# One feature moved from the one-hot matmul path to the gather path, and the global step schedule rewritten as a per-tile loop

A Trainium2 kernel in raw Bass, reviewed for correctness before it was run.

## The reference

~~~python
import numpy as np
import jax
import jax.numpy as jnp
def _softmax(x, axis=-1):
    return jax.nn.softmax(x, axis=axis)
def _gelu(x):
    return jax.nn.gelu(x, approximate=True)
def _silu(x):
    return jax.nn.silu(x)
def _sigmoid(x):
    return jax.nn.sigmoid(x)
def _layernorm(x, axis=-1, eps=1e-05):
    m = jnp.mean(x, axis=axis, keepdims=True)
    v = jnp.var(x, axis=axis, keepdims=True)
    return (x - m) / jnp.sqrt(v + eps)
def _scatter_add(tgt, idx, src, axis=0):
    return tgt.at[idx].add(src)
def _segment_sum(src, seg, n):
    return jax.ops.segment_sum(src, seg, n)
kernel_name = 'mk_dlrm_tower_d1_rec_r8_eea472'
def setup_inputs(seed: int=0):
    np.random.seed(seed)
    _w = jnp.asarray
    def _rec_inputs():
        import jax
        import jax.numpy as jnp
        _tk = jax.random.key(seed)
        ids = jnp.stack([jax.random.randint(jax.random.fold_in(_tk, 200 + f), (512,), 0, v, jnp.int32) for f, v in enumerate([125000, 1000, 1000, 1000, 1250, 1000, 12500, 1000, 12500, 1250, 1250, 1250, 12500, 12500, 12500, 12500, 1000, 1250, 1000, 1000, 1000, 12500, 1000, 12500, 1250, 1250])], axis=1)
        tbl_0 = 0.05 * jax.random.normal(jax.random.fold_in(_tk, 500 + 0), (125000, 128), jnp.float32)
        tbl_1 = 0.05 * jax.random.normal(jax.random.fold_in(_tk, 500 + 1), (1000, 128), jnp.float32)
        tbl_2 = 0.05 * jax.random.normal(jax.random.fold_in(_tk, 500 + 2), (1000, 128), jnp.float32)
        tbl_3 = 0.05 * jax.random.normal(jax.random.fold_in(_tk, 500 + 3), (1000, 128), jnp.float32)
        tbl_4 = 0.05 * jax.random.normal(jax.random.fold_in(_tk, 500 + 4), (1250, 128), jnp.float32)
        tbl_5 = 0.05 * jax.random.normal(jax.random.fold_in(_tk, 500 + 5), (1000, 128), jnp.float32)
        tbl_6 = 0.05 * jax.random.normal(jax.random.fold_in(_tk, 500 + 6), (12500, 128), jnp.float32)
        tbl_7 = 0.05 * jax.random.normal(jax.random.fold_in(_tk, 500 + 7), (1000, 128), jnp.float32)
        tbl_8 = 0.05 * jax.random.normal(jax.random.fold_in(_tk, 500 + 8), (12500, 128), jnp.float32)
        tbl_9 = 0.05 * jax.random.normal(jax.random.fold_in(_tk, 500 + 9), (1250, 128), jnp.float32)
        tbl_10 = 0.05 * jax.random.normal(jax.random.fold_in(_tk, 500 + 10), (1250, 128), jnp.float32)
        tbl_11 = 0.05 * jax.random.normal(jax.random.fold_in(_tk, 500 + 11), (1250, 128), jnp.float32)
        tbl_12 = 0.05 * jax.random.normal(jax.random.fold_in(_tk, 500 + 12), (12500, 128), jnp.float32)
        tbl_13 = 0.05 * jax.random.normal(jax.random.fold_in(_tk, 500 + 13), (12500, 128), jnp.float32)
        tbl_14 = 0.05 * jax.random.normal(jax.random.fold_in(_tk, 500 + 14), (12500, 128), jnp.float32)
        tbl_15 = 0.05 * jax.random.normal(jax.random.fold_in(_tk, 500 + 15), (12500, 128), jnp.float32)
        tbl_16 = 0.05 * jax.random.normal(jax.random.fold_in(_tk, 500 + 16), (1000, 128), jnp.float32)
        tbl_17 = 0.05 * jax.random.normal(jax.random.fold_in(_tk, 500 + 17), (1250, 128), jnp.float32)
        tbl_18 = 0.05 * jax.random.normal(jax.random.fold_in(_tk, 500 + 18), (1000, 128), jnp.float32)
        tbl_19 = 0.05 * jax.random.normal(jax.random.fold_in(_tk, 500 + 19), (1000, 128), jnp.float32)
        tbl_20 = 0.05 * jax.random.normal(jax.random.fold_in(_tk, 500 + 20), (1000, 128), jnp.float32)
        tbl_21 = 0.05 * jax.random.normal(jax.random.fold_in(_tk, 500 + 21), (12500, 128), jnp.float32)
        tbl_22 = 0.05 * jax.random.normal(jax.random.fold_in(_tk, 500 + 22), (1000, 128), jnp.float32)
        tbl_23 = 0.05 * jax.random.normal(jax.random.fold_in(_tk, 500 + 23), (12500, 128), jnp.float32)
        tbl_24 = 0.05 * jax.random.normal(jax.random.fold_in(_tk, 500 + 24), (1250, 128), jnp.float32)
        tbl_25 = 0.05 * jax.random.normal(jax.random.fold_in(_tk, 500 + 25), (1250, 128), jnp.float32)
        _rk = jax.random.fold_in(_tk, 7)
        r_bottom_output = -0.000520686 + 1.00062 * jax.random.normal(jax.random.fold_in(_rk, 101), (512, 128), jnp.float32)
        W_top1 = 0.0456912 * jax.random.normal(jax.random.fold_in(_tk, 801), (479, 512), jnp.float32)
        W_top2 = 0.0441942 * jax.random.normal(jax.random.fold_in(_tk, 802), (512, 256), jnp.float32)
        W_top3 = 0.0625 * jax.random.normal(jax.random.fold_in(_tk, 803), (256, 1), jnp.float32)
        b_top1 = jnp.zeros((512,), jnp.float32)
        b_top2 = jnp.zeros((256,), jnp.float32)
        return (r_bottom_output, ids, tbl_0, tbl_1, tbl_2, tbl_3, tbl_4, tbl_5, tbl_6, tbl_7, tbl_8, tbl_9, tbl_10, tbl_11, tbl_12, tbl_13, tbl_14, tbl_15, tbl_16, tbl_17, tbl_18, tbl_19, tbl_20, tbl_21, tbl_22, tbl_23, tbl_24, tbl_25, W_top1, b_top1, W_top2, b_top2, W_top3)
    r_bottom_output, ids, tbl_0, tbl_1, tbl_2, tbl_3, tbl_4, tbl_5, tbl_6, tbl_7, tbl_8, tbl_9, tbl_10, tbl_11, tbl_12, tbl_13, tbl_14, tbl_15, tbl_16, tbl_17, tbl_18, tbl_19, tbl_20, tbl_21, tbl_22, tbl_23, tbl_24, tbl_25, W_top1, b_top1, W_top2, b_top2, W_top3 = _rec_inputs()
    def _L0_rec_setup():
        import jax, jax.numpy as jnp
        import numpy as np
        NUM_FEATURES = 27
        _TRIU_I, _TRIU_J = np.triu_indices(NUM_FEATURES, k=1)
        key = jax.random.key(seed)
        k1, k2 = jax.random.split(key)
        bottom_output = jax.random.normal(k1, (2048, 128), dtype=jnp.float32)
        embeddings = jax.random.normal(k2, (2048, 26, 128), dtype=jnp.float32)
        return {'bottom_output': bottom_output, 'embeddings': embeddings}
    _L0_rec_all = _L0_rec_setup()
    _L0_rec_in = {k: v for k, v in _L0_rec_all.items() if k in ()}
    del _L0_rec_all
    return {'r_bottom_output': r_bottom_output, 'ids': ids, 'tbl_0': tbl_0, 'tbl_1': tbl_1, 'tbl_2': tbl_2, 'tbl_3': tbl_3, 'tbl_4': tbl_4, 'tbl_5': tbl_5, 'tbl_6': tbl_6, 'tbl_7': tbl_7, 'tbl_8': tbl_8, 'tbl_9': tbl_9, 'tbl_10': tbl_10, 'tbl_11': tbl_11, 'tbl_12': tbl_12, 'tbl_13': tbl_13, 'tbl_14': tbl_14, 'tbl_15': tbl_15, 'tbl_16': tbl_16, 'tbl_17': tbl_17, 'tbl_18': tbl_18, 'tbl_19': tbl_19, 'tbl_20': tbl_20, 'tbl_21': tbl_21, 'tbl_22': tbl_22, 'tbl_23': tbl_23, 'tbl_24': tbl_24, 'tbl_25': tbl_25, 'W_top1': W_top1, 'b_top1': b_top1, 'W_top2': W_top2, 'b_top2': b_top2, 'W_top3': W_top3}
def reference(r_bottom_output, ids, tbl_0, tbl_1, tbl_2, tbl_3, tbl_4, tbl_5, tbl_6, tbl_7, tbl_8, tbl_9, tbl_10, tbl_11, tbl_12, tbl_13, tbl_14, tbl_15, tbl_16, tbl_17, tbl_18, tbl_19, tbl_20, tbl_21, tbl_22, tbl_23, tbl_24, tbl_25, W_top1, b_top1, W_top2, b_top2, W_top3):
    import jax
    import jax.numpy as jnp
    def _L0_rec_ref(bottom_output, embeddings):
        import jax, jax.numpy as jnp
        import numpy as np
        NUM_FEATURES = 27
        _TRIU_I, _TRIU_J = np.triu_indices(NUM_FEATURES, k=1)
        all_emb = jnp.concatenate([bottom_output[:, None, :], embeddings], axis=1)
        gram = jnp.einsum('bfd,bgd->bfg', all_emb, all_emb)
        return gram[:, _TRIU_I, _TRIU_J]
    e = jnp.stack([tbl_0[ids[:, 0]], tbl_1[ids[:, 1]], tbl_2[ids[:, 2]], tbl_3[ids[:, 3]], tbl_4[ids[:, 4]], tbl_5[ids[:, 5]], tbl_6[ids[:, 6]], tbl_7[ids[:, 7]], tbl_8[ids[:, 8]], tbl_9[ids[:, 9]], tbl_10[ids[:, 10]], tbl_11[ids[:, 11]], tbl_12[ids[:, 12]], tbl_13[ids[:, 13]], tbl_14[ids[:, 14]], tbl_15[ids[:, 15]], tbl_16[ids[:, 16]], tbl_17[ids[:, 17]], tbl_18[ids[:, 18]], tbl_19[ids[:, 19]], tbl_20[ids[:, 20]], tbl_21[ids[:, 21]], tbl_22[ids[:, 22]], tbl_23[ids[:, 23]], tbl_24[ids[:, 24]], tbl_25[ids[:, 25]]], axis=1)
    z = _L0_rec_ref(r_bottom_output, e)
    z = z.reshape(z.shape[0], -1)
    h = jnp.concatenate([z, r_bottom_output], axis=1)
    h = jnp.maximum(h @ W_top1 + b_top1, 0.0)
    h = jnp.maximum(h @ W_top2 + b_top2, 0.0)
    y = h @ W_top3
    return y
_drawn_inputs = setup_inputs
def setup_inputs(seed=0):
    import zlib
    import numpy as np
    out = dict(_drawn_inputs(seed))
    spreads = {'b_top1': (0.0, 0.1), 'b_top2': (0.0, 0.1)}
    factors = {}
    for name, (base, spread) in spreads.items():
        noise = np.random.default_rng([zlib.crc32(name.encode()), seed]).standard_normal(out[name].shape)
        drawn = base * np.exp(spread * noise) if base else spread * noise
        out[name] = jnp.asarray(drawn.astype(out[name].dtype))
    for name, factor in factors.items():
        out[name] = (out[name] * factor).astype(out[name].dtype)
    return out
~~~

## The kernel before

This version passed the check below.

~~~python
import concourse.bass as bass
from concourse import mybir
from contextlib import ExitStack
P = 128
B = 512
T = B // P
D = 128
NF = 27
FP = 32
NJ = 4
Q = P // NJ
HALF = NF // 2 + 1
NBLK = 4
TOP = NF - 1 - HALF
H1, H2 = 512, 256
C1, C2 = H1 // P, H2 // P
ONEHOT = [1, 2, 3, 5, 7, 16, 18]
GATHER = [f for f in range(26) if f not in ONEHOT]
NO = len(ONEHOT)
NG = len(GATHER)
SLOTS = [0] + [f + 1 for f in GATHER] + [f + 1 for f in ONEHOT]
OR = 8
OP = 125
TB = 4
_CUTS = list(range(0, NG, TB)) + [NG, NG + 1]
BATCHES = list(zip(_CUTS[:-1], _CUTS[1:]))
NBT = len(BATCHES)
NBANK = 2
NTBL = 4
GH = 8
NH = Q // GH
def steps():
    hot = [("hot", i) for i in range(NO)]
    turn = [[("turn", t, n) for n in range(NBT)] for t in range(T)]
    gram = [[("gram", t, h) for h in range(NH)] for t in range(T)]
    late = NO - 3
    out = hot[:late]
    left = list(turn[0])
    for x in hot[late:]:
        out += [left.pop(0), left.pop(0), x]
    out += left
    left = list(turn[1])
    for x in gram[0]:
        out += [x, left.pop(0)]
    out += left
    for x, y in zip(gram[1], [("l1", 0), ("l2", 0), ("l3", 0), None]):
        out += [x, y] if y else [x]
    out += [("l1", 1)] + turn[2][:-1] + [("l2", 1)] + turn[2][-1:]
    out += gram[2][:1] + [("l3", 1)] + gram[2][1:]
    out += turn[3][:3] + [("l1", 2)] + turn[3][3:4] + [("l2", 2)] + turn[3][4:5] + [("l3", 2)] + turn[3][5:]
    return out + gram[3] + [("l1", 3), ("l2", 3), ("l3", 3)]
STEPS = steps()
FEATURES = [x for x in STEPS if x[0] in ("hot", "turn")]
TAKERS = ["act" if x[0] == "hot" or x[1] == 0 or x[2] % 2 == 0 else "dve" for x in FEATURES]
def column(s, row):
    c = s if s < row < s + HALF else s + HALF
    return c if row < NF and c < NF and c != row and s < HALF else None
def pair_place():
    places = []
    for a in range(FP // 8):
        for b in range(NBLK):
            for row in range(FP):
                c = column(NBLK * b + a, row)
                if c is not None:
                    i, j = sorted((SLOTS[row], SLOTS[c]))
                    places.append((FP * a + row, b, i * NF - i * (i + 1) // 2 + j - i - 1))
    return places
def tower(nc, bottom, ids, ids_t, tbls, w1p, w1b, b1, w2, b2, w3, out):
    fp32, bf16, fp16, i32 = (mybir.dt.float32, mybir.dt.bfloat16, mybir.dt.float16, mybir.dt.int32)
    ALU = mybir.AluOpType
    ACT = mybir.ActivationFunctionType
    ctx = ExitStack()
    with ctx:
        def sb(name, shape, dt=fp32):
            return ctx.enter_context(nc.sbuf_tensor(name, shape, dt))
        def ps(name, shape):
            return ctx.enter_context(nc.psum_tensor(name, shape, fp32))
        def sem(name):
            return ctx.enter_context(nc.semaphore(name))
        ident = sb("ident", [P, P])
        ids_sb = sb("ids_sb", [P, T, 26], i32)
        emb = sb("emb", [P, T, NG + 1, D])
        embT = sb("embT", [P, T, Q, NJ, FP])
        z_sb = sb("z_sb", [P, 2, 2, NBLK, NJ, Q])
        place_i = sb("place_i", [P, NBLK, NJ, GH], i32)
        place_f = sb("place_f", [P, NBLK, NJ, GH])
        other = sb("other", [P, NBLK, NJ, GH], i32)
        w1p_sb = sb("w1p_sb", [P, NBLK, H1])
        w1b_sb = sb("w1b_sb", [P, H1])
        w2_sb = sb("w2_sb", [P, C1, H2])
        w3_sb = sb("w3_sb", [P, C2])
        b1_sb = sb("b1_sb", [P, C1])
        b2_sb = sb("b2_sb", [P, C2])
        h1_sb = sb("h1_sb", [P, C1, P])
        h2_sb = sb("h2_sb", [P, C2, P])
        y_sb = sb("y_sb", [1, B])
        row_i = sb("row_i", [P, OR], i32)
        row_f = sb("row_f", [P, OR])
        tbl_sb = sb("tbl_sb", [P, NTBL, OR, D])
        rest_sb = sb("rest_sb", [P, 2, OR, D])
        low_sb = sb("low_sb", [P, 2, OR, D], bf16)
        ids_bc = sb("ids_bc", [P, NTBL, B], i32)
        ids_h = sb("ids_h", [P, 2, B], fp16)
        hot = sb("hot", [P, 2, OR, B], bf16)
        feat_ps = [ps(f"feat_ps{i}", [P, TB * P]) for i in range(NBANK)]
        gram_ps = [ps(f"gram_ps{i}", [P, GH, P]) for i in range(2)]
        low_ps = ps("low_ps", [P, 4, P])
        high_ps = ps("high_ps", [P, 4, P])
        h1_ps = [low_ps[:, 0, :], low_ps[:, 1, :], high_ps[:, 0, :], high_ps[:, 1, :]]
        h2_ps = [low_ps[:, 2, :], high_ps[:, 2, :]]
        y_ps = high_ps[0:1, 3, :]
        ids_in = sem("ids_in")
        bottom_in = sem("bottom_in")
        w1_in, w2_in, w3_in, bias_in = sem("w1_in"), sem("w2_in"), sem("w3_in"), sem("bias_in")
        tbl_in = [sem(f"tbl_in{i}") for i in range(NTBL)]
        idbc_in = [sem(f"idbc_in{i}") for i in range(NTBL)]
        gathered = [[sem(f"gathered{t}_{n}") for n in range(NBT)] for t in range(T)]
        const_set = sem("const_set")
        ident_zero = sem("ident_zero")
        place_set = sem("place_set")
        row_ready = sem("row_ready")
        pad_zero = sem("pad_zero")
        idh_ready = sem("idh_ready")
        rest_ready = sem("rest_ready")
        low_ready = sem("low_ready")
        hot_ready = sem("hot_ready")
        z_zero = sem("z_zero")
        place_ready = sem("place_ready")
        other_ready = sem("other_ready")
        z_ready = sem("z_ready")
        feat_done = sem("feat_done")
        feat_out = {"act": sem("feat_out_act"), "dve": sem("feat_out_dve")}
        gram_done = sem("gram_done")
        gram_out = {"act": sem("gram_out_act"), "dve": sem("gram_out_dve")}
        l1_done, l2_done, l3_done = sem("l1_done"), sem("l2_done"), sem("l3_done")
        h1_act, h1_dve, h2_act, h2_dve = sem("h1_act"), sem("h1_dve"), sem("h2_act"), sem("h2_dve")
        y_out = sem("y_out")
        stored = sem("stored")
        block = ctx.enter_context(nc.Block())
        def wait_hot(eng, i):
            eng.wait_ge(feat_done, FEATURES.index(("hot", i)) + 1)
        def wait_taken(eng, u):
            e = TAKERS[u]
            eng.wait_ge(feat_out[e], sum(TAKERS[v] == e for v in range(u + 1)))
        def wait_features(eng, t):
            last = max(FEATURES.index(("turn", t, NBT - 1)), FEATURES.index(("hot", NO - 1)))
            for e in ("act", "dve"):
                eng.wait_ge(feat_out[e], sum(TAKERS[v] == e for v in range(last + 1)))
        def take_feature(eng, copy, x):
            u = FEATURES.index(x)
            eng.wait_ge(feat_done, u + 1)
            bank = feat_ps[u % NBANK]
            if x[0] == "hot":
                src = bank[:].rearrange("p (t j q) -> p t j q", t=T, j=NJ)
                dst = embT[:, :, :, :, NG + 1 + x[1]].rearrange("p t q j -> p t j q")
            else:
                s0, s1 = BATCHES[x[2]]
                src = bank[:, 0:(s1 - s0) * P].rearrange("p (s j q) -> p j q s", s=s1 - s0, j=NJ)
                dst = embT[:, x[1], :, :, s0:s1].rearrange("p q j s -> p j q s")
            copy(dst, src).then_inc(feat_out[TAKERS[u]], 1)
        def take_gram(eng, copy, t, h, quadrants, who):
            n = t * NH + h
            eng.wait_ge(gram_done, n + 1)
            if n == 0:
                eng.wait_ge(z_zero, 1)
            if h == 0 and t >= 2:
                eng.wait_ge(l1_done, 2 * (t - 1))
            for j in quadrants:
                own = gram_ps[n % 2][FP * j:FP * (j + 1), :, FP * j:FP * (j + 1)]\
                    .rearrange("p q (w b a) -> p w b q a", w=2, a=4)
                for a in range(4):
                    nb = sum(NBLK * b + a < HALF for b in range(NBLK))
                    last = copy(z_sb[FP * a:FP * (a + 1), t % 2, :, 0:nb, j, h * GH:(h + 1) * GH],
                                own[:, :, 0:nb, :, a])
            last.then_inc(gram_out[who], 1)
        def merge(dve, t, h):
            n = t * NH + h
            for e in ("act", "dve"):
                dve.wait_ge(gram_out[e], n + 1)
            if n == 0:
                dve.wait_ge(other_ready, 1)
            part = z_sb[:, t % 2, :, :, :, h * GH:(h + 1) * GH]
            for b in range(NBLK):
                last = nc.vector.copy_predicated(part[:, 0, b], other[:, b], part[:, 1, b])
            last.then_inc(z_ready, 1)
        def relu(eng, who, out, src, bias):
            if who == "act":
                return nc.scalar.activation(out, src, ACT.Relu, bias=bias)
            return nc.vector.tensor_scalar(out, src, bias, 0.0, ALU.add, ALU.max)
        def layer1_out(eng, who, t):
            first, done = (0, h1_act) if who == "act" else (2, h1_dve)
            if t == 0:
                eng.wait_ge(bias_in, 32)
            eng.wait_ge(l1_done, 2 * t + 1 + (who == "dve"))
            for c in (first, first + 1):
                last = relu(eng, who, h1_sb[:, c, :], h1_ps[c], b1_sb[:, c:c + 1])
            last.then_inc(done, 1)
        def layer2_out(eng, who, t):
            m, done = (0, h2_act) if who == "act" else (1, h2_dve)
            eng.wait_ge(l2_done, 2 * t + 1 + m)
            relu(eng, who, h2_sb[:, m, :], h2_ps[m], b2_sb[:, m:m + 1]).then_inc(done, 1)
        @block.sync
        def _(sp):
            def load_table(i):
                if i >= NTBL:
                    wait_hot(sp, i - NTBL)
                sp.dma_start(ids_bc[:, i % NTBL, :], ids_t[ONEHOT[i]:ONEHOT[i] + 1, :].to_broadcast([P, B]))\
                  .then_inc(idbc_in[i % NTBL], 16)
                sp.dma_start(tbl_sb[0:OP, i % NTBL, :, :],
                             tbls[ONEHOT[i]].rearrange("(p r) d -> p r d", r=OR)).then_inc(tbl_in[i % NTBL], 16)
            load_table(0)
            load_table(1)
            sp.dma_start(emb[:, :, 0, :], bottom.rearrange("(t p) d -> p t d", p=P)).then_inc(bottom_in, 16)
            load_table(2)
            load_table(3)
            sp.dma_start(w1p_sb[:], w1p).then_inc(w1_in, 16)
            sp.dma_start(w1b_sb[:], w1b).then_inc(w1_in, 16)
            sp.dma_start(w2_sb[:], w2.rearrange("(k p) n -> p k n", p=P)).then_inc(w2_in, 16)
            with nc.allow_non_contiguous_dma(reason="a few hundred bias and W_top3 values"):
                sp.dma_start(b1_sb[:], b1.rearrange("(c p) -> p c", p=P)).then_inc(bias_in, 16)
                sp.dma_start(b2_sb[:], b2.rearrange("(c p) -> p c", p=P)).then_inc(bias_in, 16)
                sp.dma_start(w3_sb[:], w3.rearrange("(c p) o -> p (c o)", p=P)).then_inc(w3_in, 16)
            for i in range(NTBL, NO):
                load_table(i)
            sp.wait_ge(y_out, T)
            sp.dma_start(out.rearrange("b o -> o b"), y_sb[:]).then_inc(stored, 16)
            sp.wait_ge(stored, 16)
        @block.gpsimd
        def _(pool):
            pool.memset(ident[:], 0.0).then_inc(ident_zero, 1)
            pool.iota(row_i[:], pattern=[[1, OR]], base=0, channel_multiplier=OR).then_inc(const_set, 1)
            pool.iota(place_i[:], pattern=[[-NBLK, NBLK], [0, NJ], [0, GH]], base=0,
                      channel_multiplier=1).then_inc(place_set, 1)
            pool.wait_ge(ident_zero, 1)
            pool.affine_select(out=ident[:], in_=ident[:], compare_op=ALU.not_equal, fill=1.0, base=0,
                               pattern=[[-1, P]], channel_multiplier=1).then_inc(const_set, 1)
            pool.wait_ge(ids_in, 16)
            for t in range(T):
                for n, (s0, s1) in enumerate(BATCHES):
                    for s in range(max(s0, 1), s1):
                        f = GATHER[s - 1]
                        pool.indirect_dma_start(emb[:, t, s, :], None, tbls[f],
                                                bass.IndirectOffsetOnAxis(ids_sb[:, t, f:f + 1], 0))\
                            .then_inc(gathered[t][n], 16)
        @block.scalar
        def _(act):
            act.dma_start(ids_sb[:], ids.rearrange("(t p) f -> p t f", p=P)).then_inc(ids_in, 16)
            def cast_ids(i):
                act.wait_ge(idbc_in[i % NTBL], 16 * (i // NTBL + 1))
                if i >= 2:
                    act.wait_ge(hot_ready, OR * (i - 1))
                nc.scalar.copy(ids_h[0:OP, i % 2, :], ids_bc[0:OP, i % NTBL, :]).then_inc(idh_ready, 1)
            cast_ids(0)
            for x in STEPS:
                if x[0] == "hot" and x[1] + 1 < NO:
                    cast_ids(x[1] + 1)
                if x in FEATURES and TAKERS[FEATURES.index(x)] == "act":
                    take_feature(act, nc.scalar.copy, x)
                elif x[0] == "gram":
                    take_gram(act, nc.scalar.copy, x[1], x[2], (2, 3), "act")
                elif x[0] == "l1":
                    layer1_out(act, "act", x[1])
                elif x[0] == "l2":
                    layer2_out(act, "act", x[1])
                elif x[0] == "l3":
                    t = x[1]
                    act.wait_ge(l3_done, t + 1)
                    nc.scalar.copy(y_sb[0:1, t * P:(t + 1) * P], y_ps).then_inc(y_out, 1)
        @block.vector
        def _(dve):
            nc.vector.memset(z_sb[:].rearrange("p u w b j q -> p (u w b j q)"), 0.0).then_inc(z_zero, 1)
            dve.wait_ge(const_set, 2)
            nc.vector.tensor_copy(row_f[:], row_i[:]).then_inc(row_ready, 1)
            dve.wait_ge(row_ready, 1)
            for i in range(NO):
                b, a = i % 2, i % NTBL
                upper = tbl_sb[0:OP, a].bitcast(bf16).rearrange("p r (d w) -> p r d w", w=2)[:, :, :, 1]
                middle = rest_sb[0:OP, b].bitcast(bf16).rearrange("p r (d w) -> p r d w", w=2)[:, :, :, 1]
                dve.wait_ge(idh_ready, i + 1)
                if i >= 2:
                    wait_hot(dve, i - 2)
                for r in range(OR):
                    nc.vector.tensor_scalar(hot[0:OP, b, r, :], ids_h[0:OP, b, :], row_f[0:OP, r:r + 1],
                                            None, ALU.is_equal).then_inc(hot_ready, 1)
                dve.wait_ge(tbl_in[a], 16 * (i // NTBL + 1))
                nc.vector.tensor_tensor(rest_sb[0:OP, b], tbl_sb[0:OP, a], upper, ALU.subtract)\
                    .then_inc(rest_ready, 1)
                dve.wait_ge(rest_ready, i + 1)
                nc.vector.tensor_tensor(low_sb[0:OP, b], rest_sb[0:OP, b], middle, ALU.subtract)\
                    .then_inc(low_ready, 1)
                if i == 1:
                    nc.vector.memset(embT[:, :, :, :, NF:FP].rearrange("p t q j s -> p (t q j) s"), 0.0)\
                        .then_inc(pad_zero, 1)
                if i == 2:
                    dve.wait_ge(place_set, 1)
                    for a in range(4):
                        nc.vector.tensor_scalar(place_f[FP * a:FP * (a + 1)], place_i[FP * a:FP * (a + 1)],
                                                float(-FP * a - a - HALF // 2), None, ALU.add)\
                            .then_inc(place_ready, 1)
                    dve.wait_ge(place_ready, 4)
                    nc.vector.tensor_tensor(place_f[:], place_f[:], place_f[:], ALU.mult).then_inc(place_ready, 1)
                    dve.wait_ge(place_ready, 5)
                    nc.vector.tensor_scalar(other[:], place_f[:], float((HALF // 2 - 1) ** 2) + 0.5, None,
                                            ALU.is_gt).then_inc(other_ready, 1)
            for x in STEPS:
                if x in FEATURES and TAKERS[FEATURES.index(x)] == "dve":
                    take_feature(dve, nc.vector.tensor_copy, x)
                elif x[0] == "gram":
                    t = x[1]
                    take_gram(dve, nc.vector.tensor_copy, t, x[2], (0, 1), "dve")
                    merge(dve, t, x[2])
                elif x[0] == "l1":
                    layer1_out(dve, "dve", x[1])
                elif x[0] == "l2":
                    layer2_out(dve, "dve", x[1])
        @block.tensor
        def _(pe):
            def hot_table(i):
                b, a, u = i % 2, i % NTBL, FEATURES.index(("hot", i))
                upper = tbl_sb[0:OP, a].bitcast(bf16).rearrange("p r (d w) -> p r d w", w=2)[:, :, :, 1]
                middle = rest_sb[0:OP, b].bitcast(bf16).rearrange("p r (d w) -> p r d w", w=2)[:, :, :, 1]
                pe.wait_ge(tbl_in[a], 16 * (i // NTBL + 1))
                if u >= NBANK:
                    wait_taken(pe, u - NBANK)
                for r in range(OR):
                    pe.wait_ge(hot_ready, OR * i + r + 1)
                    nc.tensor.matmul(feat_ps[u % NBANK][:], upper[:, r, :], hot[0:OP, b, r, :],
                                     start=(r == 0), stop=False)
                pe.wait_ge(rest_ready, i + 1)
                for r in range(OR):
                    nc.tensor.matmul(feat_ps[u % NBANK][:], middle[:, r, :], hot[0:OP, b, r, :],
                                     start=False, stop=False)
                pe.wait_ge(low_ready, i + 1)
                for r in range(OR):
                    last = nc.tensor.matmul(feat_ps[u % NBANK][:], low_sb[0:OP, b, r, :], hot[0:OP, b, r, :],
                                            start=False, stop=(r == OR - 1))
                last.then_inc(feat_done, 1)
            def transposes(t, n):
                s0, s1 = BATCHES[n]
                u = FEATURES.index(("turn", t, n))
                if n == 0 and t == 0:
                    pe.wait_ge(bottom_in, 16)
                    pe.wait_ge(const_set, 2)
                pe.wait_ge(gathered[t][n], 16 * (s1 - max(s0, 1)))
                wait_taken(pe, u - NBANK)
                for s in range(s0, s1):
                    last = nc.tensor.transpose(feat_ps[u % NBANK][:, (s - s0) * P:(s - s0 + 1) * P],
                                               emb[:, t, s, :], ident[:])
                last.then_inc(feat_done, 1)
            def gram(t, h):
                if h == 0:
                    wait_features(pe, t)
                    if t == 0:
                        pe.wait_ge(pad_zero, 1)
                n = t * NH + h
                if n >= 2:
                    for who in ("act", "dve"):
                        pe.wait_ge(gram_out[who], n - 1)
                for g in range(GH):
                    q = h * GH + g
                    own = embT[:, t, q, :, :]
                    moving = bass.AP(own.tensor, own.offset, [own.ap[0], [FP, NJ], [HALF, 2], [1, 16]])
                    last = nc.tensor.matmul(
                        gram_ps[n % 2][:, g, :].rearrange("p (j w s) -> p j w s", j=NJ, w=2),
                        own.rearrange("p j s -> p (j s)"), moving, start=True, stop=True)
                last.then_inc(gram_done, 1)
            def layer1(t):
                if t == 0:
                    pe.wait_ge(w1_in, 32)
                else:
                    pe.wait_ge(y_out, t)
                for c in range(C1):
                    nc.tensor.matmul(h1_ps[c].rearrange("p (j q) -> p j q", j=NJ),
                                     w1b_sb[:, c * P:(c + 1) * P],
                                     embT[:, t, :, :, 0].rearrange("p q j -> p j q"),
                                     start=(c % 2 == 0), stop=False, skip_group_check=True)
                pe.wait_ge(z_ready, NH * (t + 1))
                for c in range(C1):
                    for b in range(NBLK):
                        rows = P if NBLK * b + 3 < HALF else FP * (HALF - NBLK * b)
                        last = nc.tensor.matmul(h1_ps[c], w1p_sb[0:rows, b, c * P:(c + 1) * P],
                                                z_sb[0:rows, t % 2, 0, b, :, :].rearrange("p j q -> p (j q)"),
                                                start=False, stop=(b == NBLK - 1), skip_group_check=True)
                    if c % 2:
                        last.then_inc(l1_done, 1)
            def layer2(t):
                if t == 0:
                    pe.wait_ge(w2_in, 16)
                pe.wait_ge(h1_act, t + 1)
                for m in range(C2):
                    for c in range(C1):
                        if m == 0 and c == 2:
                            pe.wait_ge(h1_dve, t + 1)
                        last = nc.tensor.matmul(h2_ps[m], w2_sb[:, c, m * P:(m + 1) * P], h1_sb[:, c, :],
                                                start=(c == 0), stop=(c == C1 - 1))
                    last.then_inc(l2_done, 1)
            def layer3(t):
                if t == 0:
                    pe.wait_ge(w3_in, 16)
                pe.wait_ge(h2_act, t + 1)
                pe.wait_ge(h2_dve, t + 1)
                for m in range(C2):
                    last = nc.tensor.matmul(y_ps, w3_sb[:, m:m + 1], h2_sb[:, m, :],
                                            start=(m == 0), stop=(m == C2 - 1))
                last.then_inc(l3_done, 1)
            for x in STEPS:
                if x[0] == "hot":
                    hot_table(x[1])
                elif x[0] == "turn":
                    transposes(x[1], x[2])
                elif x[0] == "gram":
                    gram(x[1], x[2])
                elif x[0] == "l1":
                    layer1(x[1])
                elif x[0] == "l2":
                    layer2(x[1])
                else:
                    layer3(x[1])
_TABLES = [f"tbl_{f}" for f in range(26)]
def kernel(**inputs):
    import numpy as _np
    import concourse.bacc as _bacc
    from concourse import mybir as _mybir
    from concourse.bass_utils import run_bass_kernel_spmd as _run
    nc = _bacc.Bacc("TRN2", target_bir_lowering=False, num_devices=1)
    pairs = NF * (NF - 1) // 2
    w1 = _np.asarray(inputs["W_top1"])
    ids = _np.asarray(inputs["ids"])
    w1_pairs = _np.zeros((P, NBLK, H1), w1.dtype)
    for part, block, row in pair_place():
        w1_pairs[part, block] = w1[row]
    laid = {
        "r_bottom_output": inputs["r_bottom_output"],
        "ids": ids,
        "ids_t": ids.T,
        **{name: inputs[name] for name in _TABLES},
        "w1_pairs": w1_pairs,
        "w1_bottom": w1[pairs:],
        "b_top1": inputs["b_top1"], "W_top2": inputs["W_top2"], "b_top2": inputs["b_top2"],
        "W_top3": inputs["W_top3"],
    }
    arrays, aps = {}, {}
    for name, a in laid.items():
        a = _np.ascontiguousarray(a)
        arrays[f"in_{name}_dram"] = a
        aps[name] = nc.dram_tensor(f"in_{name}_dram", a.shape, _mybir.dt.from_np(a.dtype),
                                   kind="ExternalInput").ap()
    out = nc.dram_tensor("out_0_dram", (B, 1), _mybir.dt.float32, kind="ExternalOutput").ap()
    tower(nc, aps["r_bottom_output"], aps["ids"], aps["ids_t"], [aps[n] for n in _TABLES],
          aps["w1_pairs"], aps["w1_bottom"], aps["b_top1"], aps["W_top2"], aps["b_top2"],
          aps["W_top3"], out)
    r = _run(nc, [arrays], core_ids=[0])
    return r.results[0]["out_0_dram"]
~~~

## The change

The change shortens the list of features looked up by one-hot matmuls from seven to six, so feature 18 is fetched by indirect DMA with the other gathered features. This makes the gathered set exactly 20, which with the bottom output fills five batches of four plus a final batch of one. The hand-interleaved order of table lookups, transposes, Gram blocks and MLP layers is replaced by a compact list per batch tile. Each tile's Gram and layer work is woven between the transposes of the next tile, and all three compute engines walk the same list.

~~~diff
--- before.py
+++ after.py
@@ -13,17 +13,17 @@
 NBLK = 4
 TOP = NF - 1 - HALF
 H1, H2 = 512, 256
 C1, C2 = H1 // P, H2 // P
-ONEHOT = [1, 2, 3, 5, 7, 16, 18]
+ONEHOT = [1, 2, 3, 5, 7, 16]
 GATHER = [f for f in range(26) if f not in ONEHOT]
 NO = len(ONEHOT)
 NG = len(GATHER)
 SLOTS = [0] + [f + 1 for f in GATHER] + [f + 1 for f in ONEHOT]
 OR = 8
 OP = 125
 TB = 4
-_CUTS = list(range(0, NG, TB)) + [NG, NG + 1]
+_CUTS = [*range(0, NG, TB), NG, NG + 1]
 BATCHES = list(zip(_CUTS[:-1], _CUTS[1:]))
 NBT = len(BATCHES)
 NBANK = 2
 NTBL = 4
@@ -31,25 +31,19 @@
 NH = Q // GH
 def steps():
     hot = [("hot", i) for i in range(NO)]
     turn = [[("turn", t, n) for n in range(NBT)] for t in range(T)]
-    gram = [[("gram", t, h) for h in range(NH)] for t in range(T)]
-    late = NO - 3
-    out = hot[:late]
-    left = list(turn[0])
-    for x in hot[late:]:
-        out += [left.pop(0), left.pop(0), x]
-    out += left
-    left = list(turn[1])
-    for x in gram[0]:
-        out += [x, left.pop(0)]
-    out += left
-    for x, y in zip(gram[1], [("l1", 0), ("l2", 0), ("l3", 0), None]):
-        out += [x, y] if y else [x]
-    out += [("l1", 1)] + turn[2][:-1] + [("l2", 1)] + turn[2][-1:]
-    out += gram[2][:1] + [("l3", 1)] + gram[2][1:]
-    out += turn[3][:3] + [("l1", 2)] + turn[3][3:4] + [("l2", 2)] + turn[3][4:5] + [("l3", 2)] + turn[3][5:]
-    return out + gram[3] + [("l1", 3), ("l2", 3), ("l3", 3)]
+    out = hot[:-3] + turn[0][:2] + hot[-3:-2] + turn[0][2:4] + hot[-2:-1] + turn[0][4:] + hot[-1:]
+    for t in range(T - 1):
+        gram = [("gram", t, h) for h in range(NH)]
+        l1, l2, l3 = ([(layer, t)] for layer in ("l1", "l2", "l3"))
+        turns = [[x] for x in turn[t + 1][:4]] + [turn[t + 1][4:]]
+        order = {0: [gram[:1], turns[0], gram[1:3], turns[1], gram[3:], turns[2], l1, turns[3], l2, l3, turns[4]],
+                 1: [gram[:3], turns[0], gram[3:], turns[1], l1, turns[2], l2, l3, turns[3], turns[4]],
+                 2: [gram[:3], turns[0], gram[3:], turns[1], l1, turns[2], l2, l3, turns[3], turns[4]]}[t]
+        out += sum(order, [])
+    t = T - 1
+    return out + [("gram", t, h) for h in range(NH)] + [("l1", t), ("l2", t), ("l3", t)]
 STEPS = steps()
 FEATURES = [x for x in STEPS if x[0] in ("hot", "turn")]
 TAKERS = ["act" if x[0] == "hot" or x[1] == 0 or x[2] % 2 == 0 else "dve" for x in FEATURES]
 def column(s, row):
~~~

## The check

The check is the build for the chip, then a run in the instruction-level simulator with its race detector on. The run must end, and the outputs must be finite and agree with the reference within bounds. The ways it can end:

A. it passes
B. a data race: two accesses to the same memory (SBUF, PSUM or DRAM) that nothing orders, a PSUM bank conflict among them
C. a semaphore race: a wait that different increments can meet, or an increment or clear that is not ordered with a wait and can change what the wait sees
D. deadlock or hang: instructions wait on each other for ever, whether the build finds the cycle, the simulator stops, or the run times out
E. NaN or inf turns up in an output or on the way
F. wrong values: finite, but they differ from the reference by more than the check allows
G. a read of memory that was never written or still holds another tile's data, or an access out of bounds
H. the build refuses the kernel: no space, an operand or instruction that the hardware rules do not allow, or a check of the builder such as low-precision accumulation
I. the chip stops the program with an error

## The review, before the run

**Derived constants.** `NO=6` and `NG=20`. `_CUTS` is 0,4,8,12,16,20,21, so there are six batches of sizes 4,4,4,4,4,1, and `NBT` stays 6. `emb` has 21 slots. One-hot columns `NG + 1 + x[1]` are 21..26, and the pad is 27..31. A batch of four fills 512 fp32, exactly one bank.

`SLOTS`, built from the same `GATHER` and `ONEHOT` as the device layout, drives the host's `pair_place()`, so `w1_pairs` is re-laid to match. The remaining one-hot tables all have 1000 = 125·8 rows, and `tbl_18` has 1000 rows for ids below 1000.

**Memory.** `emb` grows by 2 KiB per partition. Summing every SBUF tensor gives about 194,048 bytes per partition, against roughly 208 KiB usable by the Trainium skill's SBUF page. PSUM is unchanged at 2+4+1+1 = 8 banks.

**Completeness of `steps()`.** The hots come out as 0,1,2, then 3, 4 and 5. `turn[0]` is cut `[:2]`, `[2:4]`, `[4:]`. For t=0 the Gram slices are `[:1]`, `[1:3]`, `[3:]`; for t=1 and t=2 they are `[:3]`, `[3:]`. Every `turns` entry 0..4 and every layer appears once. `FEATURES` has 30 unique items: hot5 at 11, turn1 at 12..17, turn2 at 18..23, turn3 at 24..29.

**Order against waits.** This new order deserves the least trust.
- `wait_features` uses last = 11, 17, 23, 29 for t = 0..3, and each precedes its Gram. At t=0 the DVE count is 0, as it was in the earlier version.
- `layer1(t)` needs `z_ready` of `NH * (t + 1)` and `y_out` of t. All four Gram blocks of t and `l3(t-1)` come earlier in the list.
- `l2` and `l3` are now adjacent. PE stalls on `h2_act` and `h2_dve`, but ACT and DVE need only PE's `l2_done` at that point.
- `take_gram` for t=2 and t=3 waits for `l1_done` of 2 and 4, both earlier in the list.

All engines follow one order, and each wait points to an earlier item or to the producer of the same item.

**DVE preamble.** All six one-hot builds precede DVE's walk. The deepest wait on `feat_done` is `wait_hot(dve, 3)`, which is `feat_done >= 6`. It covers hot0..2, turn0_0, turn0_1 and hot3, all taken by ACT. `cast_ids(5)` runs at item hot4 and needs `hot_ready >= 32` (builds 0..3) and SP's table 5, which waits only for hot1. No cycle.

**Feature banks.** PE writes `feat_ps[u % NBANK]` after `wait_taken(pe, u - NBANK)`. The count is computed from the same `TAKERS`, so a change of parity or taker carries through.

**Gather semaphores.** Each `gathered[t][n]` receives 16 per gather: 48 for n=0, 64 for n=1..4, 16 for n=5. The wait `16 * (s1 - max(s0, 1))` equals the whole total.

**Table slots.** Tables 4 and 5 reuse slots 0 and 1 after hot0 and hot1 finish. PE waited on `rest_ready` and `hot_ready` before that, so the DVE and ACT reads are over.

**Tower banks.** ACT reads `low_ps` while PE fills `high_ps`. Layer 2 waits for `h1_act` before writing the low bank and for `h1_dve` before writing the high one. Layer 3 waits for both h2 outputs, and the next layer 1 waits for `y_out`. This also covers reuse of `h1_sb` and `h2_sb`.

**`z_sb` and `gram_ps`.** Parity reuse of `z_sb` is held by `l1_done`. Gram block n waits for both `gram_out` counters to reach n-1.

**embT.** Transposes of t+1 write a disjoint t range while PE reads t. The moving pattern reaches offset 125 of 128. Pad columns are covered by `pad_zero`.

**Numerics.** Feature 18 now passes through a fp32 gather and transpose, no less exact than the three-way bf16 split.

Chances: A 93, B 2, C 1, D 1.5, E 0.3, F 1, G 0.5, H 0.5, I 0.2.
Forecast: A

## The result

The version passed the check.

## An earlier try

An earlier version of this change was refused by the build:

~~~text
IndexError: slice (Some(0), Some(640), None) for dimension 1 is out of range [0, 512] for [128, 512]
  line 446, in kernel: tower(nc, aps["r_bottom_output"], aps["ids"], aps["ids_t"], [aps[n] for n in _TABLES],
  line 242, in tower: @block.scalar
  line 255, in _: take_feature(act, nc.scalar.copy, x)
  line 155, in take_feature: src = bank[:, 0:(s1 - s0) * P].rearrange("p (s j q) -> p j q s", s=s1 - s0, j=NJ)
~~~

From that version to this one:

~~~diff
--- before.py
+++ after.py
@@ -14,7 +14,7 @@
 TOP = NF - 1 - HALF
 H1, H2 = 512, 256
 C1, C2 = H1 // P, H2 // P
-ONEHOT = [1, 2, 3, 5, 7]
+ONEHOT = [1, 2, 3, 5, 7, 16]
 GATHER = [f for f in range(26) if f not in ONEHOT]
 NO = len(ONEHOT)
 NG = len(GATHER)
@@ -22,7 +22,7 @@
 OR = 8
 OP = 125
 TB = 4
-_CUTS = [*range(0, NG - 1, TB), NG, NG + 1]
+_CUTS = [*range(0, NG, TB), NG, NG + 1]
 BATCHES = list(zip(_CUTS[:-1], _CUTS[1:]))
 NBT = len(BATCHES)
 NBANK = 2
@@ -32,20 +32,17 @@
 def steps():
     hot = [("hot", i) for i in range(NO)]
     turn = [[("turn", t, n) for n in range(NBT)] for t in range(T)]
-    gram = [[("gram", t, h) for h in range(NH)] for t in range(T)]
-    out = list(hot)
-    for n, x in enumerate(turn[0]):
-        out.insert(out.index(hot[min(NO - 1, NO - 3 + n // 2)]) + (n >= 4), x) if n < 6 else out.append(x)
-    left = list(turn[1])
-    for x in gram[0]:
-        out += [x, left.pop(0)]
-    out += left
-    for x, y in zip(gram[1], [("l1", 0), ("l2", 0), ("l3", 0), None]):
-        out += [x, y] if y else [x]
-    out += turn[2][:3] + [("l1", 1)] + turn[2][3:4] + [("l2", 1)] + turn[2][4:]
-    out += gram[2][:1] + [("l3", 1)] + gram[2][1:]
-    out += turn[3][:3] + [("l1", 2)] + turn[3][3:4] + [("l2", 2)] + turn[3][4:5] + [("l3", 2)] + turn[3][5:]
-    return out + gram[3] + [("l1", 3), ("l2", 3), ("l3", 3)]
+    out = hot[:-3] + turn[0][:2] + hot[-3:-2] + turn[0][2:4] + hot[-2:-1] + turn[0][4:] + hot[-1:]
+    for t in range(T - 1):
+        gram = [("gram", t, h) for h in range(NH)]
+        l1, l2, l3 = ([(layer, t)] for layer in ("l1", "l2", "l3"))
+        turns = [[x] for x in turn[t + 1][:4]] + [turn[t + 1][4:]]
+        order = {0: [gram[:1], turns[0], gram[1:3], turns[1], gram[3:], turns[2], l1, turns[3], l2, l3, turns[4]],
+                 1: [gram[:3], turns[0], gram[3:], turns[1], l1, turns[2], l2, l3, turns[3], turns[4]],
+                 2: [gram[:3], turns[0], gram[3:], turns[1], l1, turns[2], l2, l3, turns[3], turns[4]]}[t]
+        out += sum(order, [])
+    t = T - 1
+    return out + [("gram", t, h) for h in range(NH)] + [("l1", t), ("l2", t), ("l3", t)]
 STEPS = steps()
 FEATURES = [x for x in STEPS if x[0] in ("hot", "turn")]
 TAKERS = ["act" if x[0] == "hot" or x[1] == 0 or x[2] % 2 == 0 else "dve" for x in FEATURES]
~~~

## Which parts matter

Each of these was run through the same check:

- the change without its part at lines 17 to 17 (from `ONEHOT = [1, 2, 3, 5, 7, 16, 18]`) of the kernel before: passed the check
- the change without its part at lines 25 to 25 (from `_CUTS = list(range(0, NG, TB)) + [NG, NG + 1]`) of the kernel before: passed the check
- the change without its part at lines 35 to 51 (from `gram = [[("gram", t, h) for h in range(NH)] for t in range(T)]`) of the kernel before: passed the check

## Why

Three things had to survive: the batch arithmetic, the dependencies under the new step order, and the memory shared across the reordered steps.

**Batch widths.** With six one-hot features `NG` is 20, and `_CUTS = [*range(0, NG, TB), NG, NG + 1]` gives 0, 4, 8, 12, 16, 20, 21. No batch exceeds four slots, so `bank[:, 0:(s1 - s0) * P]` stops at 512.

The earlier try had five one-hot features (`NG` 21) and `range(0, NG - 1, TB)`. Its cuts were 0, 4, 8, 12, 16, 21, 22, so one batch held five slots. The build refused it with "slice (Some(0), Some(640), None) for dimension 1 is out of range [0, 512]".

By arithmetic, at `NG` 20 either `range` gives the same cuts, so moving to six features alone would have removed the wide batch. The two edits were not run apart.

**Parts left out.** With seven one-hot features the batches are 4, 4, 4, 4, 3, 1, and the new `steps()` passed. With six features the old `steps()` passed too. The `_CUTS` rewrite yields an identical list and passed in either form. So neither the list nor the schedule depends on the other half of the change.

**First phase.** At six features the prefix up to `("hot", 5)` is the same in the old and new `steps()`: hot 0 to 2, two turns, hot 3, two turns, hot 4, two turns, hot 5. DVE runs all six table builds before it walks `STEPS`. Its build 5 waits on `idh_ready` of 6, from the `cast_ids(5)` that ACT issues at item hot 4.

That is safe because `x[1] == 0` in `TAKERS` gives every t=0 batch to ACT. Without that clause, DVE would take `("turn", 0, 1)` after its builds. PE's `("turn", 0, 2)` would wait for that copy. ACT would wait for `("turn", 0, 2)` before reaching `cast_ids(5)`, on which DVE's build 5 waits: a deadlock (not run).

**Gram inputs.** Hot 5 follows all of `turn[0]`. `wait_features` takes the `max` of the last turn's index and the last hot's index, so PE waits for 12 ACT copies. Using the turn index alone would ask for 11 and leave one-hot column 26 unordered (not run).

**Layers.** `l2` and `l3` of t = 0 to 2 now stand side by side. PE in `layer3` waits on `h2_act` and `h2_dve`. ACT and DVE reach `layer2_out` after items whose waits are met by work placed before `l2` or outside the list, so nothing waits forward. `("l3", t - 1)` still precedes `("l1", t)`, which needs `pe.wait_ge(y_out, t)`. All four Gram blocks of t precede `("l1", t)`, which needs `z_ready` of `NH * (t + 1)`.

**Reuse.** Parity reuse of `z_sb` is held by `eng.wait_ge(l1_done, 2 * (t - 1))`. Feature banks are held by `wait_taken(pe, u - NBANK)`, which counts from the same `TAKERS`. In `low_ps` and `high_ps`, layer 2 writes only after `h1_act`, and after `h1_dve` for the high bank. Each gather semaphore is awaited at its full total, such as 64 for a batch of four gathers.

**Not settled.** The pass does not show whether the new order is faster. It also does not show that five or eight one-hot features would work with the present cuts; neither was run.

## On a chip

The two tower banks rely on the even `c` matmul's `start` clearing the written-bits of the whole bank, so that the odd `c` group overwrites; the Trainium skill's PSUM page gives this as measured on trn2. `w1_in`, `bias_in` and every `gathered` semaphore are awaited at their full totals, which the skill's DMA page says is the only value that means the data has landed. Slots 0 and 1 of `tbl_in` and `idbc_in` are awaited at 16 and later at 32, and SP issues the second load of a slot after `wait_hot` shows that the first has been used. Engine timing under the new order on a chip, and any gain in speed, rest on nothing shown.

## The review in hindsight

The forecast was right. The step that decided it was reading the schedule as one list shared by PE, ACT and DVE and checking that each wait points to an earlier item or the same one, then treating the DVE preamble apart because it runs outside that list. The batch sizes 4, 4, 4, 4, 4, 1 were worked out as numbers; the same arithmetic applied to the earlier try's cuts exposes its refused 640-wide slice.

One real thinness: the preamble was closed with "all taken by ACT" without stating that this depends on the `x[1] == 0` clause in `TAKERS`. With t=0 batches split between ACT and DVE by batch parity, the same prefix would form a cycle through `cast_ids(5)`. The review also did not notice that the prefix is unchanged from the old `steps()` at six features, which would have narrowed the risk of the new order to the Gram and layer interleaving.

## What to carry to other kernels

When a list length drives batch cuts, write the cuts out for the new length and compare the widest batch with the bank: the earlier try fell to one batch of five slots in a bank that holds four. When several engines walk one shared schedule, check each wait against the position of its producer in that list, and separately check any engine that does work before it enters the list. When several DMAs feed one semaphore, recompute the awaited total after the batches change, since the Trainium skill's DMA page says only the full count proves that the data landed.
